# A change to a kernel

A Trainium2 kernel in raw Bass. Each change is traced through the code before it is run; then its result is given, and at the end why.

## The inputs

From the reference program:

~~~python
kernel_name = 'mk_seq_postln_d1_jaxref_r4_9dc92a'
_drawn_inputs = setup_inputs
def setup_inputs(seed: int=0):
    np.random.seed(seed)
    _w = jnp.asarray
    def _L0_attn_setup():
        import jax, jax.numpy as jnp
        import numpy as np
        D_MODEL = 256
        D_STATE = 64
        EXPAND = 2
        D_INNER = D_MODEL * EXPAND
        DT_RANK = 32
        B, L = (4, 1024)
        key = jax.random.key(seed)
        ks = jax.random.split(key, 8)
        s = lambda fan_in: 1.0 / np.sqrt(fan_in)
        return {'x': jax.random.normal(ks[0], (B, L, D_MODEL), dtype=jnp.float32), 'W_in': jax.random.uniform(ks[1], (2 * D_INNER, D_MODEL), minval=-s(D_MODEL), maxval=s(D_MODEL)), 'conv_w': jax.random.uniform(ks[2], (D_INNER, 1, 4), minval=-s(4), maxval=s(4)), 'conv_b': jax.random.uniform(ks[3], (D_INNER,), minval=-s(4), maxval=s(4)), 'W_x': jax.random.uniform(ks[4], (DT_RANK + 2 * D_STATE, D_INNER), minval=-s(D_INNER), maxval=s(D_INNER)), 'W_dt': jax.random.uniform(ks[5], (D_INNER, DT_RANK), minval=-s(DT_RANK), maxval=s(DT_RANK)), 'b_dt': jax.random.uniform(ks[6], (D_INNER,), minval=-s(DT_RANK), maxval=s(DT_RANK)), 'W_out': jax.random.uniform(ks[7], (D_MODEL, D_INNER), minval=-s(D_INNER), maxval=s(D_INNER))}
    _L0_attn_in = _L0_attn_setup()
    def _L0_ffn_setup():
        import jax, jax.numpy as jnp
        import numpy as np
        E = 16
        K = 4
        NG = 4
        TG = 2
        SCALE = 2.5
        NORM_TOPK = True
        H = 256
        I = 128
        SH_I = I * 2
        B, S = (2, 512)
        key = jax.random.key(seed)
        ks = jax.random.split(key, 9)
        def w(k, shape, fan_in):
            return jax.random.normal(k, shape, jnp.float32) * (1.0 / np.sqrt(fan_in))
        return {'hidden_states': jax.random.normal(ks[0], (B, S, H), jnp.float32), 'gate_w': w(ks[1], (E, H), H), 'gate_bias': jnp.zeros((E,), jnp.float32), 'Wg': w(ks[2], (E, I, H), H), 'Wu': w(ks[3], (E, I, H), H), 'Wd': w(ks[4], (E, H, I), I), 'Ws_g': w(ks[5], (SH_I, H), H), 'Ws_u': w(ks[6], (SH_I, H), H), 'Ws_d': w(ks[7], (H, SH_I), SH_I)}
    _L0_ffn_in = _L0_ffn_setup()
    _d = {'L0_attn_x': _L0_attn_in['x'], 'L0_attn_W_in': _L0_attn_in['W_in'], 'L0_attn_conv_w': _L0_attn_in['conv_w'], 'L0_attn_conv_b': _L0_attn_in['conv_b'], 'L0_attn_W_x': _L0_attn_in['W_x'], 'L0_attn_W_dt': _L0_attn_in['W_dt'], 'L0_attn_b_dt': _L0_attn_in['b_dt'], 'L0_attn_W_out': _L0_attn_in['W_out'], 'L0_ffn_gate_w': _L0_ffn_in['gate_w'], 'L0_ffn_gate_bias': _L0_ffn_in['gate_bias'], 'L0_ffn_Wg': _L0_ffn_in['Wg'], 'L0_ffn_Wu': _L0_ffn_in['Wu'], 'L0_ffn_Wd': _L0_ffn_in['Wd'], 'L0_ffn_Ws_g': _L0_ffn_in['Ws_g'], 'L0_ffn_Ws_u': _L0_ffn_in['Ws_u'], 'L0_ffn_Ws_d': _L0_ffn_in['Ws_d']}
    _x0 = _d['L0_attn_x']
    _d['L0_attn_x'] = jax.random.normal(jax.random.fold_in(jax.random.key(seed), 1), (2, 2048, 256), dtype=_x0.dtype)
    del _x0
    return _d
def setup_inputs(seed=0):
    import zlib
    import numpy as np
    out = dict(_drawn_inputs(seed))
    spreads = {'L0_ffn_gate_bias': (0.0, 0.1)}
    factors = {'L0_attn_W_x': 6.592, 'L0_attn_W_dt': 6.322, 'L0_attn_b_dt': 5.03}
    for name, (base, spread) in spreads.items():
        noise = np.random.default_rng([zlib.crc32(name.encode()), seed]).standard_normal(out[name].shape)
        drawn = base * np.exp(spread * noise) if base else spread * noise
        out[name] = jnp.asarray(drawn.astype(out[name].dtype))
    for name, factor in factors.items():
        out[name] = (out[name] * factor).astype(out[name].dtype)
    return out
~~~

## The kernel

This version passes the check below. Parts that the changes do not touch are left out, as marked.

~~~python
import concourse.bass as bass
from concourse import mybir
from contextlib import ExitStack
P = 128
F32 = mybir.dt.float32
F32R = mybir.dt.float32r
BF16 = mybir.dt.bfloat16
I32 = mybir.dt.int32
ALU = mybir.AluOpType
ACT = mybir.ActivationFunctionType
AX_X = mybir.AxisListType.X
EPS = 1e-5
SCALE = 2.5
TOP = 4
GROUPS_KEPT = 2
LOWEST = 3e38
RSQRT_MAGIC = float(0x5F3759DF)
NEWTON = 3
EXP_MAX = 2.0 ** 60
def mamba_moe(nc, x_tok, x_T, w_in_T, conv_w, conv_b, w_x_T, w_dt_T, b_dt, w_out_T,
              gate_w_T, gate_bias, wg_T, wu_T, wd_T, ws_g_T, ws_u_T, ws_d_T, out, seq_len):
    N, D = x_tok.shape
    DI = w_in_T.shape[1] // 2
    R = w_dt_T.shape[0]
    TAPS = conv_w.shape[2]
    E, _, I = wg_T.shape
    SH = ws_d_T.shape[0]
    T = 512
    NT = N // T
    SUB = T // P
    KD, KI, KS = D // P, DI // P, SH // P
    NG = 4
    EG = E // NG
    ROW = D + 2 * E
    HALVES = 2
    HT = NT // HALVES
    CAP = N // HALVES + P
    IDLE = E * CAP
    HALF = IDLE + P
    RING = 4
    HTILES = -(-(N // HALVES * TOP // P + E) // (SUB * RING)) * SUB * RING
    NTILES = HALVES * HTILES
    HALO = TAPS - 1
    x_buf = nc.dram_tensor("x_buf", (HALVES * HALF, ROW), F32).ap()
    y_buf = nc.dram_tensor("y_buf", (TOP * N, D), F32).ap()
    with ExitStack() as ctx:
        def sb(name, shape, dt=F32, scope=ctx):
            return scope.enter_context(nc.sbuf_tensor(name, shape, dt))
        def sem(name):
            return ctx.enter_context(nc.semaphore(name))
        psum = ctx.enter_context(nc.psum_tensor("psum", [P, 8, T], F32))
# ... lines 52 to 68 left out
        NORMED = N // HALVES // P
# ... lines 70 to 106 left out
        before = p1sb("before", [P, NG, NG])
# ... lines 108 to 165 left out
        def at_least_alone(eng, name, n):
            if isinstance(n, int):
                return at_least(eng, name, n)
            n = eng.to_reg(n)
            eng.wait_ge(s["ones_ready"], 1)
            eng.wait_ge(s[name], n)
        def at_least(eng, name, n):
            if isinstance(n, int) and n <= 0:
                return
            eng.wait_ge(s[name], n)
        TABLE_STEPS = 16
        def table_bank(h, i):
            at = (3 * SUB + 1) * E + i * HTILES
            return psum[0:1, (3, 5)[h], at:at + HTILES]
        NORM_STEPS = 4 + 3 * NEWTON
        NQ = NTILES // SUB
        def quad(j, u):
            return RING * j + u, u % RING, j + u // RING, u % 2
        def table_values(eng, table, q, most):
            return nc.values_load_multi_w_load_instructions(
                table[0:1, bass.ds(SUB * q, SUB)], engines=(eng.engine,), min_val=0, max_val=most,
                skip_runtime_bounds_check_because="the table is clamped to these bounds")[1]
        def quads_left(j):
            return RING if isinstance(j, int) and j == NB - 1 else 2 * RING
        def is_first(j, u):
            return isinstance(j, int) and j == 0 and u == 0
        HQ, HB = HTILES // SUB, HTILES // SUB // RING
        NB = HALVES * HB
        HG = HT
        assert HB > HG
        def half_of(j, u):
            return ((j if isinstance(j, int) else j.min_val) * RING + u) // HQ
        def group_of(j):
            return j - (NB - HG)
        def each_quad(eng, iteration):
            def body(j):
                for u in range(RING):
                    iteration(j, u)
# ... lines 204 to 211 left out
        def sums_beside(j):
            return (j if isinstance(j, int) else j.min_val) >= NB - HG
        LAG = 2
        def block_beside(j, u):
            first = isinstance(j, int) and j == NB - HG
            if not sums_beside(j) or first and u < LAG:
                return []
            return [(group_of(j) - (u < LAG), (u - LAG) % SUB)]
        blocks_behind = [(HG - 1, i) for i in range(SUB - LAG, SUB)]
        def y_left(eng, j, u):
            q, slot, turn, par = quad(j, u)
            if isinstance(q, int) and q < 0:
                return
            h = half_of(j, u)
            at_least(eng, f"y_sent{par}_{h}", 16 * SUB * (RING // 2 * (turn - h * HB) + slot // 2 + 1))
        def results_sent(eng, h):
            for par in range(2):
                at_least(eng, f"y_sent{par}_{h}", 16 * SUB * HQ // 2)
        def norm_blocks(k):
            return (0, SUB * HG) if k == 0 else (SUB * (HG + k - 1), SUB)
        def slots_of(g):
            n = g - HG
            return [((i + SUB) if n % 2 == 0 else i, n // 2 + 1 if n % 2 == 0 else HG + n // 2 + 1) for i in range(SUB)]
        def sum_of(g, i):
            return psum[:, 2 * (g - HG) + i // 2, (i % 2) * D:(i % 2 + 1) * D]
        PART = E // 4
        gu_parts = [slice(i * PART, (i + 1) * PART) for i in range(4)]
        d_parts = [slice(0, E // 2), slice(E // 2, E)]
        GU_POOL = 4
        CONV_DVE = KI // 2
        STEPS_DVE, STEPS_POOL = HALO * CONV_DVE, HALO * (KI - CONV_DVE)
        tap_out = [sg[:, 0, :], sg[:, 1, :], sh[:, 0, :], sh[:, 1, :], zs[:, 2, :], zs[:, 3, :]]
        assert len(tap_out) == STEPS_POOL
        def tap_added(eng, t, n):
            if isinstance(t, int) and not 0 < t < NT:
                return
            at_least(eng, "conv_step_pool", STEPS_POOL * t + n)
# ... lines 249 to 251 left out
        def _(sp_):
            sp_.dma_start(win_f, w_in_T.rearrange("(k p) n -> p k n", p=P)).then_inc(s["w_in_in"], 16)
            def load_x(t):
                at_least(sp_, "x_hi_done", t)
                at_least(sp_, "x_lo_done", t)
                sp_.dma_start(xT[:, :, :], x_T.rearrange("(k p) n -> p k n", p=P)[:, :, bass.ds(t * T, T)]) \
                   .then_inc(s["xT_in"], 16)
            def load_tok(t):
                at_least(sp_, "ln_in", 2 * t)
                sp_.dma_start(xtok, x_tok.rearrange("(n p) d -> p n d", p=P)[:, bass.ds(t * SUB, SUB), :]) \
                   .then_inc(s["xtok_in"], 16)
# ... lines 263 to 292 left out
            def pads(g):
                for first in table_values(sp_, pad_at, g, HALVES * HALF - P):
                    sp_.dma_start(x_buf[bass.ds(first, P), :], pad_row[:, :]).then_inc(s["pads_out"], 16)
            EQ = E // SUB
            assert HB - 1 >= EQ
            def rows_sent(h):
                at_least(sp_, "pads_out", 16 * (HALVES + (h + 1) * E))
                at_least(sp_, "sent", 16 * SUB * TOP * HT * (h + 1))
# ... lines 301 to 309 left out
            def load_results(g, i, u, n):
                at_least(sp_, f"y_used{u}", n - 1)
                sp_.dma_start(y_in[u][:, :, :], y_buf.rearrange("(k n p) d -> p n k d", k=TOP, p=P)
                              [:, bass.ds(SUB * g + i, 1), :, :].squeeze(1)).then_inc(s[f"y_in{u}"], 16)
            def load_tiles(j, u):
                q, slot, turn, _ = quad(j, u)
                if isinstance(j, int) and j == HB and u == 0:
                    rows_sent(1)
                    at_least(sp_, "table_done", 4)
# ... lines 319 to 322 left out
                for g, i in block_beside(j, u):
                    if isinstance(g, int) and g == 0 and i == 0:
                        results_sent(sp_, 0)
                    load_results(g, i, i, g + 1)
                if not isinstance(j, int) and j.min_val == 1 and u == RING - 1:
                    at_least(sp_, "pad_at_done", 2)
                    pads(EQ - 1 + j)
# ... lines 330 to 338 left out
        def _(pool):
# ... lines 340 to 362 left out
            def conv(t):
                for n in range(STEPS_POOL):
                    c = CONV_DVE + n // HALO
                    at_least(pool, "tap_done", STEPS_POOL * (t - 1) + n + 1)
                    if n % HALO:
                        tap_added(pool, t, n)
                    nc.gpsimd.tensor_tensor(xc[:, c, :], xc[:, c, :], tap_out[n], ALU.add) \
                             .then_inc(s["conv_step_pool"], 1)
# ... lines 371 to 377 left out
            def x_low(t):
                at_least(pool, "x_hi_done", t + 1)
                at_least(pool, "s1_mm", 2 * KI * t)
                nc.gpsimd.tensor_tensor(x_lo[:, :, :], xT[:, :, :], x_hi[:, :, :].bitcast(F32), ALU.subtract) \
                         .then_inc(s["x_lo_done"], 1)
# ... lines 383 to 393 left out
            def tile(t, first=False, more=True):
                conv(t + 1)
                gate_product(t + 1)
                if more:
                    x_low(t + 2)
                if not first:
                    send(t - 1)
# ... lines 401 to 413 left out
            def pair(g, i, u, n):
                at_least(pool, f"y_in{u}", 16 * n)
                nc.gpsimd.tensor_tensor(y_in[u][:, 0:2, :], y_in[u][:, 0:2, :], y_in[u][:, 2:4, :], ALU.add) \
                         .then_inc(s["y_paired"], 1)
            def send_results(j, u):
                q, slot, turn, par = quad(j, u)
                if sums_beside(j) and not (isinstance(j, int) and (group_of(j), u) in blocks_behind):
                    pair(group_of(j), u, u, group_of(j) + 1)
                at_least_alone(pool, "y_evac", q + 1)
# ... lines 423 to 432 left out
        def split_mm(pe, o, w_hi, w_lo, v_hi, v_lo, start, stop):
            pe.matmul(o, w_hi, v_hi, start=start, stop=False)
            pe.matmul(o, w_hi, v_lo, start=False, stop=False)
            return pe.matmul(o, w_lo, v_hi, start=False, stop=stop)
        @block.tensor
        def _(pe):
            def in_proj(t, chunks):
                for j in chunks:
                    if j == 0:
                        at_least(pe, "x_hi_done", t + 1)
                        at_least(pe, "x_lo_done", t + 1)
                    at_least(pe, "s1_evac", 2 * KI * t + j - 1)
                    for k in range(KD):
                        mm = split_mm(pe, psum[:, j % 2, :], win_hi[:, k, j * P:(j + 1) * P],
                                      win_lo[:, k, j * P:(j + 1) * P], x_hi[:, k, :], x_lo[:, k, :],
                                      k == 0, k == KD - 1)
                    mm.then_inc(s["s1_mm"], 1)
            def dt_in(t):
                at_least(pe, "dt_lo", t)
                for c in range(KI):
                    at_least(pe, "xc_done", KI * t + c + 1)
                    mm = pe.matmul(psum[0:2 * R, 2, :], wx[:, c, :], xc[:, c, :], start=c == 0, stop=c == KI - 1)
                mm.then_inc(s["wx_mm"], 1)
            def dt_out(t, chunks):
                at_least(pe, "dt_lo", t + 1)
                at_least(pe, "x1T_h", t)
                at_least(pe, "x1T_l", t)
                for c in chunks:
                    if c >= 2:
                        at_least(pe, "sp_done", KI * t + c - 1)
                    pe.matmul(psum[:, 4 + c % 2, :], wdt_hi[:, c * P:(c + 1) * P], dt[:, :], start=True, stop=False)
                    pe.matmul(psum[:, 4 + c % 2, :], wdt_lo[:, c * P:(c + 1) * P], dt[0:R, :],
                              start=False, stop=True).then_inc(s["wdt_mm"], 1)
            def out_proj(t):
                at_least(pe, "y_done", KI * (t + 1))
                for b in range(SUB):
                    o = psum[:, 4 + b // 2, (b % 2) * D:(b % 2 + 1) * D]
                    for c in range(KI):
                        mm = pe.matmul(o, m[:, c, b * P:(b + 1) * P], wout[:, c, :], start=c == 0, stop=c == KI - 1)
                    if b % 2:
                        mm.then_inc(s["wout_mm"], 1)
            def transposes(t):
                for b in range(SUB):
                    at_least(pe, "x1_done", SUB * t + b + 1)
                    for k in range(KD):
                        mm = pe.transpose(psum[:, 4 + k, b * P:(b + 1) * P], x1[:, b, k * P:(k + 1) * P], ident[:, :])
                mm.then_inc(s["xt_mm"], 1)
            def gate(t):
                at_least(pe, "x1T_h", t + 1)
                at_least(pe, "x1T_l", t + 1)
                at_least(pe, "gate_sum", t)
                for b in range(SUB):
                    r = slice(b * P, (b + 1) * P)
                    for k in range(KD):
                        o = psum[:, 3, b * 2 * E:(b + 1) * 2 * E]
                        pe.matmul(o, x1T_hi[:, k, r], gw_split[:, k, :], start=k == 0, stop=False)
                        mm = pe.matmul(o, x1T_lo[:, k, r], gw_split[:, k, :], start=False, stop=k == KD - 1)
                mm.then_inc(s["gate_mm"], 1)
            def shared_up(t, i):
                at_least(pe, "res_done", 2 * t)
                at_least(pe, "h_done", KS * t + i)
                for j in range(2):
                    c = slice(j * SH + i * P, j * SH + (i + 1) * P)
                    for k in range(KD):
                        mm = split_mm(pe, psum[:, 6 + j, :], wsgu_hi[:, k, c], wsgu_lo[:, k, c],
                                      x1T_hi[:, k, :], x1T_lo[:, k, :], k == 0, k == KD - 1)
                mm.then_inc(s["sgu_mm"], 1)
            def ranks(t):
                at_least(pe, "sel_done", t + 1)
                at_least(pe, "routed", t)
                for b in range(SUB):
                    o = psum[:, 3, (2 * SUB + b) * E:(2 * SUB + b + 1) * E]
                    pe.matmul(o, tri[:, :], sel16[:, b, :], start=True, stop=b == 0)
                    for q in range(b):
                        pe.matmul(o, ones[:, :], sel16[:, q, :], start=False, stop=q == b - 1)
                for b in range(SUB):
                    mm = pe.matmul(psum[:, 3, 3 * SUB * E:(3 * SUB + 1) * E], ones[:, :], sel16[:, b, :],
                                   start=b == 0, stop=b == SUB - 1)
                mm.then_inc(s["rank_mm"], 1)
            def shared_down(t):
                at_least(pe, "h_done", KS * (t + 1))
                for b in range(SUB):
                    o = psum[:, 6 + b // 2, (b % 2) * D:(b % 2 + 1) * D]
                    for c in range(KS):
                        mm = pe.matmul(o, sh[:, c, b * P:(b + 1) * P], wsd[:, c, :], start=c == 0, stop=c == KS - 1)
                    if b % 2:
                        mm.then_inc(s["sd_mm"], 1)
            def table_mm(h):
                at_least(pe, "table_step", TABLE_STEPS * (h + 1))
                for i, v in enumerate((tile_ef, tile_row)):
                    mm = pe.matmul(table_bank(h, i), v[:, :], ident[:, 0:HTILES], start=True, stop=True)
                mm.then_inc(s["table_mm"], 1)
            def tile(t, first=False, last=False):
                dt_out(t, range(0, 2))
                if not last:
                    in_proj(t + 1, range(0, KI))
                dt_out(t, range(2, KI))
                if not first:
                    shared_up(t - 1, 0)
                if not last:
                    in_proj(t + 1, range(KI, KI + 2))
                out_proj(t)
                if not last:
                    in_proj(t + 1, range(KI + 2, 2 * KI))
                if not first:
                    shared_up(t - 1, 1)
                if last:
                    table_mm(0)
                if not first and not last:
                    ranks(t - 1)
                if not last:
                    dt_in(t + 1)
                transposes(t)
                if last:
                    ranks(t - 1)
                if not first:
                    shared_down(t - 1)
                gate(t)
            pe.wait_ge(s["win_h"], 1)
            pe.wait_ge(s["win_l"], 1)
            in_proj(0, range(2 * KI))
            pe.wait_ge(s["w_x_in"], 32)
            dt_in(0)
            pe.wait_ge(s["wdt_h"], 1)
            pe.wait_ge(s["wdt_l"], 1)
            pe.wait_ge(s["w_out_in"], 16)
            pe.wait_ge(s["id_ready"], 1)
            pe.wait_ge(s["gw_h"], 1)
            pe.wait_ge(s["gw_l"], 1)
            tile(0, first=True)
            pe.wait_ge(s["tri_ready"], 1)
            pe.wait_ge(s["ones_ready"], 1)
            pe.wait_ge(s["wsgu_h"], 1)
            pe.wait_ge(s["wsgu_l"], 1)
            pe.wait_ge(s["w_sd_in"], 16)
            tile(1)
            with pe.Fori(2, NT - 1) as t:
                tile(t)
            tile(NT - 1, last=True)
            shared_up(NT - 1, 0)
            shared_up(NT - 1, 1)
            ranks(NT - 1)
            def tile_experts(q):
                return table_values(pe, tile_e, q, E - 1)
            def turn_x(j, u):
                q, slot, turn, par = quad(j, u)
                at_least(pe, f"tile_in{slot}", 16 * SUB * (turn + 1))
                for k in range(KD):
                    at_least(pe, "t_l", KD * (q - 1) + k + 1)
                    for i in range(SUB):
                        mm = pe.transpose(psum[:, 2 + k, i * P:(i + 1) * P],
                                          tiles_in[:, slot, i, k * P:(k + 1) * P], ident[:, :])
                    mm.then_inc(s["t_mm"], 1)
            def gate_up(j, u, experts):
                q, slot, turn, par = quad(j, u)
                at_least(pe, "t_l", KD * (q + 1))
                at_least(pe, "e_mul", SUB * q)
                for i, e in enumerate(experts):
                    o = psum[:, i // 2, (i % 2) * 2 * I:(i % 2 + 1) * 2 * I]
                    r = slice(i * P, (i + 1) * P)
                    for k in range(KD):
                        w_hi, w_lo = (w[:, bass.ds(e, 1), k, :].squeeze(1) for w in (ew_gu_hi, ew_gu_lo))
                        pe.matmul(o, t_hi[par][:, k, r], w_hi, start=k == 0, stop=False)
                        pe.matmul(o, t_hi[par][:, k, r], w_lo, start=False, stop=False)
                        mm = pe.matmul(o, t_lo[par][:, k, r], w_hi, start=False, stop=k == KD - 1)
                mm.then_inc(s["gu_mm"], 1)
            def turn_act(j, u):
                q, slot, turn, par = quad(j, u)
                at_least(pe, "e_mul", SUB * (q + 1))
                at_least(pe, "a_l", q)
                for i in range(SUB):
                    mm = pe.transpose(psum[:, 4, i * P:(i + 1) * P], e_act[:, i, :], ident[:, :])
                mm.then_inc(s["at_mm"], 1)
            def down(j, u, experts):
# ... lines 607 to 620 left out
            def iteration(j, u):
# ... lines 622 to 629 left out
                if u + 1 < left:
                    gate_up(j, u + 1, experts)
                if isinstance(j, int) and j == 0:
                    if u == 2:
                        table_mm(1)
# ... lines 635 to 655 left out
        def _(act):
            A = nc.scalar.activation
            def split_x(t):
                at_least(act, "xT_in", 16 * (t + 1))
                at_least(act, "s1_mm", 2 * KI * t)
                A(x_hi[:, :, :], xT[:, :, :], ACT.Copy).then_inc(s["x_hi_done"], 1)
# ... lines 662 to 692 left out
            def dt_high(t):
                at_least(act, "wx_mm", t + 1)
                at_least(act, "wdt_mm", KI * t)
                A(dt[:, :], psum[0:2 * R, 2, :], ACT.Copy).then_inc(s["dt_hi"], 1)
            def exps(t, chunks):
                for c in chunks:
                    at_least(act, "wdt_mm", KI * t + c + 1)
                    at_least(act, "y_done", KI * t)
                    A(sp[:, c, :], psum[:, 4 + c % 2, :], ACT.Exp, bias=dtbias[:, c:c + 1]).then_inc(s["exp_done"], 1)
            def logs(t, chunks):
                for c in chunks:
                    at_least(act, "exp_clamped", KI * t + c + 1)
                    A(sp[:, c, :], sp[:, c, :], ACT.Ln, bias=1.0).then_inc(s["ln_done"], 1)
            def x1T_high(t):
                at_least(act, "xt_mm", t + 1)
                at_least(act, "sgu_mm", KS * t)
                A(x1T_hi[:, :, :], psum[:, 4:4 + KD, :], ACT.Copy).then_inc(s["x1T_h"], 1)
            def gate_exp(t):
                at_least(act, "gate_sum", t + 1)
                A(score[:, :, :], score[:, :, :], ACT.Exp, scale=-1.0).then_inc(s["gate_exp"], 1)
            def shared_silu(t, i):
                at_least(act, "sgu_mm", KS * t + i + 1)
                tap_added(act, t + 2, i + 1)
                A(sg[:, i, :], psum[:, 6, :], ACT.Silu).then_inc(s["ssilu"], 1)
            def copy_row(t, row=row):
                at_least(act, "x1_done", SUB * (t + 1))
                if row is not row_end:
                    at_least(act, "sent", 16 * SUB * TOP * t)
                A(row[:, :, 0:D], x1[:, :, :], ACT.Copy).then_inc(s["row_x"], 1)
                A(res[:, bass.ds(t * SUB, SUB), :], x1[:, :, :], ACT.Copy, scale=2.0).then_inc(s["x1_twice"], 1)
            def weights_high(i):
                at_least(act, "raw_in", 16 * 3 * E)
                at_least(act, "s1_mm", 2 * KI * NT)
                at_least(act, "m_done", KI * NT)
                at_least(act, "wx_mm", NT)
                A(ew_gu_hi[:, gu_parts[i], :, :], raw_gu[:, gu_parts[i], :, :], ACT.Copy).then_inc(s["ew_hi"], 1)
            def tile(t, first=False, last=False, more=True):
                exps(t, range(0, 2))
                if not last:
                    conv_in(t + 1, range(0, 1))
                logs(t, range(0, 2))
                if not last:
                    conv_in(t + 1, range(1, KI))
                exps(t, range(2, KI))
                if not last:
                    taps_out(t + 1, range(0, 1))
                logs(t, range(2, KI))
                if not last:
                    taps_out(t + 1, range(1, STEPS_POOL))
                if last:
                    weights_high(0)
                if not first:
                    shared_silu(t - 1, 0)
                if last:
                    weights_high(1)
                if not last:
                    silu_z(t + 1, range(0, 2))
                if not first:
                    copy_row(t - 1)
                if last:
                    weights_high(2)
                if not last:
                    silu_xc(t + 1)
                    silu_z(t + 1, range(2, KI))
                if not first:
                    shared_silu(t - 1, 1)
                if last:
                    weights_high(3)
                if more:
                    split_x(t + 2)
                if not last:
                    dt_high(t + 1)
                nc.scalar.preload_act_table_set("natural_log_exp_and_others")
                x1T_high(t)
                if last:
                    copy_row(t, row_end)
                gate_exp(t)
# ... lines 770 to 800 left out
            def x_high(j, u, k):
                q, slot, turn, par = quad(j, u)
                at_least(act, "t_mm", KD * q + k + 1)
                at_least(act, "gu_mm", q - 1)
                A(t_hi[par][:, k, :], psum[:, 2 + k, :], ACT.Copy).then_inc(s["t_h"], 1)
            def gate_silu(j, u):
                q, slot, turn, par = quad(j, u)
                at_least(act, "gu_mm", q + 1)
                at_least(act, "e_mul", SUB * q)
                A(g_act[:, :, :], psum[:, 0:2, :].rearrange("p a (b i) -> p (a b) i", i=2 * I)[:, :, 0:I],
                  ACT.Silu).then_inc(s["g_silu"], 1)
            def act_high(j, u):
                q, slot, turn, par = quad(j, u)
                at_least(act, "at_mm", q + 1)
                at_least(act, "y_mm", q)
                A(a_hi[:, :], psum[:, 4, :], ACT.Copy).then_inc(s["a_h"], 1)
            def result(j, u):
                q, slot, turn, par = quad(j, u)
                at_least(act, "y_mm", q + 1)
                y_left(act, j, u - 2)
                A(y_out[par][:, :, :], psum[:, 6:8, :].rearrange("p a (b d) -> p (a b) d", d=D), ACT.Copy) \
                    .then_inc(s["y_evac"], 1)
# ... lines 823 to 852 left out
        def _(dve):
            V = nc.vector
            def f32(ap):
                return ap.bitcast(F32)
            def inverse_root(v, neg_half, half_bits, y, h, name, n):
                def then(ins):
                    nonlocal n
                    n = n + 1
                    ins.then_inc(s[name], 1)
                    dve.wait_ge(s[name], n)
# ... lines 863 to 871 left out
            def halo(t):
                at_least(dve, "conv_step", STEPS_DVE * t)
                at_least(dve, "conv_step_pool", STEPS_POOL * t)
                at_least(dve, "s1_evac", 2 * KI * (t - 1) + KI)
                V.tensor_scalar(xs[:, :, 0:HALO], xs[:, :, T:T + HALO], keep[:, bass.ds(t, 1)], None, ALU.mult) \
                 .then_inc(s["halo_done"], 1)
            def conv(t, chunks):
                for c in chunks:
                    for k in range(HALO):
                        n = STEPS_DVE * t + HALO * c + k
                        if k == 0:
                            at_least(dve, "s1_evac", 2 * KI * t + c + 1)
                            at_least(dve, "halo_done", t + 1)
                        elif c < CONV_DVE:
                            at_least(dve, "conv_step", n)
                        else:
                            at_least(dve, "conv_step_pool", n - STEPS_DVE)
                        V.scalar_tensor_tensor(xc[:, c, :], xs[:, c, k:k + T], taps[:, c, k:k + 1], xc[:, c, :],
                                               ALU.mult, ALU.add).then_inc(s["conv_step"] if c < CONV_DVE else s["conv_step_pool"], 1)
            def dt_low(t):
                at_least(dve, "dt_hi", t + 1)
                V.tensor_tensor(dt[R:2 * R, :], psum[R:2 * R, 2, :], f32(dt[R:2 * R, :]), ALU.subtract) \
                 .then_inc(s["dt_lo"], 1)
            def clamp(t, chunks):
                for c in chunks:
                    at_least(dve, "exp_done", KI * t + c + 1)
                    V.tensor_scalar(sp[:, c, :], sp[:, c, :], EXP_MAX, None, ALU.min).then_inc(s["exp_clamped"], 1)
            def softplus(t, chunks):
                for c in chunks:
                    at_least(dve, "ln_done", KI * t + c + 1)
                    V.scalar_tensor_tensor(sp[:, c, :], psum[:, 4 + c % 2, :], dtbias[:, c:c + 1], sp[:, c, :],
                                           ALU.add, ALU.max).then_inc(s["sp_done"], 1)
                for c in chunks:
                    at_least(dve, "sp_done", KI * t + c + 1)
                    at_least(dve, "m_done", KI * t + c + 1)
                    V.tensor_tensor(m[:, c, :], m[:, c, :], sp[:, c, :], ALU.mult).then_inc(s["y_done"], 1)
            def layer_norm(t):
                at_least(dve, "xtok_in", 16 * (t + 1))
                at_least(dve, "row_x", t)
                at_least(dve, "x1_twice", t)
                for h in range(2):
                    at_least(dve, "wout_mm", 2 * t + h + 1)
                    V.scalar_tensor_tensor(x1[:, 2 * h:2 * h + 2, :], xtok[:, 2 * h:2 * h + 2, :], 2.0,
                                           psum[:, 4 + h, :].rearrange("p (b d) -> p b d", d=D),
                                           ALU.mult, ALU.add).then_inc(s["ln_in"], 1)
                for b in range(SUB):
                    at_least(dve, "ln_in", 2 * t + b // 2 + 1)
                    V.bn_stats(stats[:, b, :], x1[:, b, :]).then_inc(s["bn"], 1)
                for b in range(SUB):
                    at_least_alone(dve, "bn", SUB * t + b + 1)
                    V.bn_aggr(mv[:, b, :], stats[:, b, :]).then_inc(s["bn_mv"], 1)
                dve.wait_ge(s["bn_mv"], SUB * (t + 1))
                n = NORM_STEPS * t
                V.tensor_scalar(var[:, :], mv[:, :, 1], EPS, None, ALU.add).then_inc(s["norm_step"], 1)
                dve.wait_ge(s["norm_step"], n + 1)
                inverse_root(var[:, :], neg_half[:, :], half_bits[:, :], rstd[:, :], newton[:, :], "norm_step", n + 1)
                for b in range(SUB):
                    V.tensor_scalar(x1[:, b, :], x1[:, b, :], mv[:, b, 0:1], rstd[:, b:b + 1],
                                    ALU.subtract, ALU.mult).then_inc(s["x1_done"], 1)
            def x1T_low(t):
                at_least(dve, "x1T_h", t + 1)
                V.tensor_tensor(x1T_lo[:, :, :], psum[:, 4:4 + KD, :], f32(x1T_hi[:, :, :]), ALU.subtract) \
                 .then_inc(s["x1T_l"], 1)
            def shared_act(t, i):
                at_least(dve, "ssilu", KS * t + i + 1)
                tap_added(dve, t + 2, KS + i + 1)
                at_least(dve, "sd_mm", 2 * t)
                V.tensor_tensor(sh[:, i, :], sg[:, i, :], psum[:, 7, :], ALU.mult).then_inc(s["h_done"], 1)
            def residual(t):
                for h in range(2):
                    at_least(dve, "sd_mm", 2 * t + h + 1)
                    at_least(dve, "x1_twice", t + 1)
                    r = res[:, bass.ds(t * SUB + 2 * h, 2), :]
                    V.tensor_tensor(r, r, psum[:, 6 + h, :].rearrange("p (b d) -> p b d", d=D), ALU.add) \
                     .then_inc(s["res_done"], 1)
            done = [0]
            STEPS = 45
            def step(ins, t, wait=True, alone=False):
                done[0] += 1
                ins.then_inc(s["route_step"], 1)
                if wait:
                    (at_least_alone if alone else at_least)(dve, "route_step", STEPS * t + done[0])
            def flat(ap):
                return ap.rearrange("p b e -> p (b e)")
            def route(t):
                done[0] = 0
                dve.wait_ge(s["gate_mm"], t + 1)
                V.tensor_reduce(score[:, :, :], psum[:, 3, 0:2 * SUB * E].rearrange("p (b i e) -> p b e i", i=2, e=E),
                                axis=AX_X, op=ALU.add).then_inc(s["gate_sum"], 1)
                dve.wait_ge(s["gate_exp"], t + 1)
                step(V.tensor_scalar(flat(sfc[:, :, :]), flat(score[:, :, :]), 1.0, None, ALU.add), t)
                step(V.reciprocal(flat(score[:, :, :]), flat(sfc[:, :, :])), t)
                step(V.tensor_tensor(sfc[:, :, :], score[:, :, :],
                                     gbias[:, :].unsqueeze(1).to_broadcast([P, SUB, E]), ALU.add), t)
                grp = flat(sfc[:, :, :]).rearrange("p (g j k) -> p g j k", j=2, k=2)
                mx, mn = (v[:, :, :, :].rearrange("p b g k -> p (b g) k") for v in (pmx, pmn))
                step(V.tensor_tensor(mx, grp[:, :, 0, :], grp[:, :, 1, :], ALU.max), t, False)
                step(V.tensor_tensor(mn, grp[:, :, 0, :], grp[:, :, 1, :], ALU.min), t)
                step(V.tensor_tensor(g1[:, :], mx[:, :, 0], mx[:, :, 1], ALU.max), t, False)
                step(V.tensor_tensor(g2[:, :], mx[:, :, 0], mx[:, :, 1], ALU.min), t, False)
                step(V.tensor_tensor(g3[:, :], mn[:, :, 0], mn[:, :, 1], ALU.max), t)
                step(V.tensor_tensor(g2[:, :], g2[:, :], g3[:, :], ALU.max), t)
                step(V.tensor_tensor(gsc[:, :], g1[:, :], g2[:, :], ALU.add), t)
            def pick(t):
                gs = gsc[:, :].rearrange("p (b g) -> p b g", g=NG)
                one, other = (gs.unsqueeze(a).to_broadcast([P, SUB, NG, NG]) for a in (3, 2))
                ca, cb = (v[:, :, :, :] for v in (cmp_a, cmp_b))
                step(V.tensor_tensor(ca, other, one, ALU.is_gt), t, False)
                step(V.tensor_tensor(cb, other, one, ALU.is_equal), t)
                step(V.tensor_tensor(cb, cb, before[:, :, :].unsqueeze(1).to_broadcast([P, SUB, NG, NG]), ALU.mult), t)
                step(V.tensor_tensor(ca, ca, cb, ALU.add), t)
                step(V.tensor_reduce(g1[:, :], ca.rearrange("p b g k -> p (b g) k"), axis=AX_X, op=ALU.add), t)
                step(V.tensor_scalar(gkeep[:, :], g1[:, :], float(GROUPS_KEPT), None, ALU.is_lt), t)
                step(V.tensor_scalar(gpen[:, :], gkeep[:, :], 1.0, LOWEST, ALU.subtract, ALU.mult), t, False)
                pk = picked[:, :, :].rearrange("p b (g j) -> p (b g) j", j=EG)
                sf = sfc[:, :, :].rearrange("p b (g j) -> p (b g) j", j=EG)
                step(V.tensor_tensor(pk, sf, gkeep[:, :].unsqueeze(2).to_broadcast([P, SUB * NG, EG]), ALU.mult), t)
                step(V.tensor_tensor(pk, pk, gpen[:, :].unsqueeze(2).to_broadcast([P, SUB * NG, EG]), ALU.add),
                     t, alone=True)
                for b in range(SUB):
                    step(V.max(top8[:, b, :], picked[:, b, :]), t, b == SUB - 1)
            def choose(t, row=row):
                fourth = top8[:, :, TOP - 1:TOP].to_broadcast([P, SUB, E])
                step(V.tensor_tensor(above[:, :, :], picked[:, :, :], fourth, ALU.is_gt), t, False)
                step(V.tensor_tensor(equal[:, :, :], picked[:, :, :], fourth, ALU.is_equal), t)
                step(V.tensor_reduce(nabove[:, :], above[:, :, :], axis=AX_X, op=ALU.add), t, False)
                step(V.tensor_tensor_scan(flat(posn[:, :, :]), flat(block_start[:, :, :]), flat(equal[:, :, :]), 0.0,
                                          ALU.mult, ALU.add), t)
                step(V.tensor_tensor(posn[:, :, :], posn[:, :, :],
                                     nabove[:, :].unsqueeze(2).to_broadcast([P, SUB, E]), ALU.add), t)
                step(V.scalar_tensor_tensor(posn[:, :, :], posn[:, :, :], float(TOP), equal[:, :, :],
                                            ALU.is_le, ALU.mult), t)
                step(V.tensor_tensor(sel[:, :, :], posn[:, :, :], above[:, :, :], ALU.add), t)
                V.tensor_copy(sel16[:, :, :], sel[:, :, :]).then_inc(s["sel_done"], 1)
                step(V.tensor_tensor(wsel[:, :, :], score[:, :, :], sel[:, :, :], ALU.mult), t, False)
                step(V.tensor_tensor_scan(flat(slots[:, :, :]), flat(ones_f[:, :, :]), flat(sel[:, :, :]), 0.0,
                                          ALU.mult, ALU.add), t)
                step(V.tensor_reduce(wsum[:, :], wsel[:, :, :], axis=AX_X, op=ALU.add), t)
                step(V.tensor_scalar(wsum[:, :], wsum[:, :], 1e-20, None, ALU.add), t)
                step(V.reciprocal(nabove[:, :], wsum[:, :]), t)
                if row is not row_end:
                    at_least(dve, "sent", 16 * SUB * TOP * t)
                step(V.scalar_tensor_tensor(row[:, :, D:D + E], wsel[:, :, :], SCALE,
                                            nabove[:, :].unsqueeze(2).to_broadcast([P, SUB, E]),
                                            ALU.mult, ALU.mult), t, False)
                step(V.scalar_tensor_tensor(row[:, :, D + E:ROW], slots[:, :, :], float(N),
                                            tok_row[:, :].unsqueeze(2).to_broadcast([P, SUB, E]),
                                            ALU.mult, ALU.add), t)
                step(V.tensor_scalar(tok_row[:, :], tok_row[:, :], float(T), None, ALU.add), t)
            def place(t, row_id=row_id):
                dve.wait_ge(s["rank_mm"], t + 1)
                rank = psum[:, 3, 2 * SUB * E:3 * SUB * E].rearrange("p (b e) -> p b e", e=E)
                c = t + t // HT
                before_t, behind_t = (counts[:, bass.ds(c + i, 1), :] for i in range(2))
                step(V.tensor_tensor(posn[:, :, :], rank, before_t.to_broadcast([P, SUB, E]), ALU.add), t)
                step(V.tensor_tensor(behind_t.squeeze(1), before_t.squeeze(1),
                                     psum[:, 3, 3 * SUB * E:(3 * SUB + 1) * E], ALU.add), t)
                step(V.scalar_tensor_tensor(posn[:, :, :], posn[:, :, :], 1.0, sel[:, :, :],
                                            ALU.add, ALU.mult), t, alone=True)
                for b in range(SUB):
                    step(V.max(pos8[:, b, :], posn[:, b, :]), t, b == SUB - 1)
                V.tensor_scalar(row_id[:, :, :], pos8[:, :, 0:TOP], 1.0, None, ALU.subtract).then_inc(s["routed"], 1)
                assert done[0] == STEPS, done[0]
            def table(h):
                n = [h * TABLE_STEPS]
                def then(ins):
                    n[0] += 1
                    ins.then_inc(s["table_step"], 1)
                    dve.wait_ge(s["table_step"], n[0])
                c = counts[:, h * (HT + 1) + HT, :]
                V.tensor_copy(pad_at[:, h * E:(h + 1) * E], c[0:1, :]).then_inc(s["pad_at_done"], 1)
                at_least(dve, "table_mm", h)
                then(V.scalar_tensor_tensor(ntile, c, -float(h * HALF), region[:, :], ALU.add, ALU.subtract))
                then(V.tensor_scalar(ntile_i[:, :], ntile, float(P - 1), None, ALU.add))
                then(V.tensor_scalar(ntile_i[:, :], ntile_i[:, :], P.bit_length() - 1, None, ALU.arith_shift_right))
                then(V.tensor_copy(ends[0][:, 8:8 + E], ntile_i[:, :]))
                then(V.tensor_scalar(row_step[:, :], ends[0][:, 8:8 + E], -float(P), float(CAP), ALU.mult, ALU.add))
                for i, d in enumerate((1, 2, 4, 8)):
                    a, b = ends[(0, 1, 2, 1)[i]], ends[(1, 2, 1, 2)[i]]
                    then(V.tensor_tensor(b[:, 8:8 + E], a[:, 8:8 + E], a[:, 8 - d:8 - d + E], ALU.add))
                then(V.tensor_tensor(is_past, tile_no[:, :].to_broadcast([P, E]), ends[2][:, 8:8 + E], ALU.is_ge))
                then(V.tensor_tensor(past_step, is_past, row_step[:, :], ALU.mult))
                then(V.tensor_reduce(tile_ef[:, :], is_past, axis=AX_X, op=ALU.add))
                then(V.tensor_scalar(tile_ef[:, :], tile_ef[:, :], float(E - 1), None, ALU.min))
                then(V.tensor_reduce(tile_row[:, :], past_step, axis=AX_X, op=ALU.add))
                then(V.scalar_tensor_tensor(tile_row[:, :], tile_no[:, :], float(P), tile_row[:, :], ALU.mult, ALU.add))
                then(V.tensor_scalar(tile_row[:, :], tile_row[:, :], float(IDLE), float(h * HALF), ALU.min, ALU.add))
                assert n[0] == TABLE_STEPS * (h + 1), n[0]
            def table_out(h):
                at_least(dve, "table_mm", h + 1)
                for i, v in enumerate((tile_e, tile_at)):
                    V.tensor_copy(v[:, h * HTILES:(h + 1) * HTILES], table_bank(h, i)).then_inc(s["table_done"], 1)
            def weights_low(i):
                at_least(dve, "ew_hi", i + 1)
                at_least(dve, "wout_mm", 2 * NT)
                r = gu_parts[i]
                V.tensor_tensor(ew_gu_lo[:, r, :, :], raw_gu[:, r, :, :], f32(ew_gu_hi[:, r, :, :]), ALU.subtract) \
                 .then_inc(s["ew_lo"], 1)
            def tile(t, first=False, last=False, more=True):
                if not last:
                    halo(t + 1)
                if not first:
                    route(t - 1)
                clamp(t, range(0, 2))
                if not first:
                    pick(t - 1)
                softplus(t, range(0, 2))
                if not last:
                    conv(t + 1, range(0, 1))
                clamp(t, range(2, KI))
                softplus(t, range(2, KI))
                if not last:
                    conv(t + 1, range(1, 2))
                if not first:
                    shared_act(t - 1, 0)
                    if last:
                        table(0)
                    if not last:
                        choose(t - 1)
                layer_norm(t)
                if not first:
                    shared_act(t - 1, 1)
                    if last:
                        table_out(0)
                        choose(t - 1)
                    place(t - 1)
                if not last:
                    dt_low(t + 1)
                x1T_low(t)
                if not first:
                    residual(t - 1)
            dve.wait_ge(s["win_h"], 1)
            V.tensor_tensor(win_lo[:, :, :], win_f, f32(win_hi[:, :, :]), ALU.subtract).then_inc(s["win_l"], 1)
            V.memset(keep[:, :], 1.0).then_inc(s["keep_one"], 1)
            V.memset(xs[:, :, T:T + HALO], 0.0).then_inc(s["keep_one"], 1)
            dve.wait_ge(s["keep_one"], 2)
            for t in range(0, NT, seq_len // T):
                V.memset(keep[:, t:t + 1], 0.0).then_inc(s["keep_ready"], 1)
            V.memset(ones_f[:, :, :], 1.0).then_inc(s["pre_zero"], 1)
            V.memset(block_start[:, :, 1:E], 1.0).then_inc(s["pre_zero"], 1)
            V.memset(block_start[:, :, 0:1], 0.0).then_inc(s["pre_zero"], 1)
            for v in ends:
                V.memset(v[:, 0:8], 0.0).then_inc(s["pre_zero"], 1)
            dve.wait_ge(s["keep_ready"], N // seq_len)
            dve.wait_ge(s["consts_in"], 64)
            halo(0)
            conv(0, range(KI))
            dve.wait_ge(s["wdt_h"], 1)
            V.tensor_tensor(wdt_lo[:, :], wdt_f[0:R, :], f32(wdt_hi[0:R, :]), ALU.subtract).then_inc(s["wdt_l"], 1)
            dt_low(0)
            dve.wait_ge(s["gw_h"], 1)
            V.tensor_tensor(gw_lo, gw[:, :, :], f32(gw_hi), ALU.subtract).then_inc(s["gw_l"], 1)
            dve.wait_ge(s["wsgu_h"], 1)
            V.tensor_tensor(wsgu_lo[:, :, :], wsgu_f, f32(wsgu_hi[:, :, :]), ALU.subtract).then_inc(s["wsgu_l"], 1)
            dve.wait_ge(s["before_ready"], 1)
            dve.wait_ge(s["const_ready"], 5)
            dve.wait_ge(s["pre_zero"], 3 + len(ends))
            tile(0, first=True)
            tile(1)
            with dve.Fori(2, NT - 2) as t:
                tile(t)
            tile(NT - 2, more=False)
            tile(NT - 1, last=True, more=False)
            for i in range(GU_POOL, len(gu_parts)):
                weights_low(i)
            route(NT - 1)
            shared_act(NT - 1, 0)
            pick(NT - 1)
            choose(NT - 1, row_end)
            shared_act(NT - 1, 1)
            place(NT - 1, row_id_end)
            def tile_experts(q):
                return table_values(dve, tile_e, q, E - 1)
            def x_low(j, u, k):
                q, slot, turn, par = quad(j, u)
                at_least(dve, "t_h", KD * q + k + 1)
                V.tensor_tensor(t_lo[par][:, k, :], psum[:, 2 + k, :], f32(t_hi[par][:, k, :]), ALU.subtract) \
                 .then_inc(s["t_l"], 1)
            def weigh(j, u):
                q, slot, turn, par = quad(j, u)
                up = psum[:, 0:2, :].rearrange("p a (b i) -> p (a b) i", i=2 * I)
                experts = tile_experts(q)
                at_least(dve, "g_silu", q + 1)
                at_least(dve, "at_mm", q)
                for i, e in enumerate(experts):
                    V.scalar_tensor_tensor(e_act[:, i, :], g_act[:, i, :], tiles_in[:, slot, i, bass.ds(D + e, 1)],
                                           up[:, i, I:2 * I], ALU.mult, ALU.mult).then_inc(s["e_mul"], 1)
                return experts
            def result_rows(j, u, experts):
                q, slot, turn, par = quad(j, u)
                y_left(dve, j, u - RING)
                for i, e in enumerate(experts):
                    V.tensor_copy(y_id[slot][:, i:i + 1], tiles_in[:, slot, i, bass.ds(D + E + e, 1)]) \
                     .then_inc(s["y_id_done"], 1)
            def act_low(j, u):
                q, slot, turn, par = quad(j, u)
                at_least(dve, "a_h", q + 1)
                V.tensor_tensor(a_lo[:, :], psum[:, 4, :], f32(a_hi[:, :]), ALU.subtract).then_inc(s["a_l"], 1)
            def block_sum(g, i, u, n):
                x2 = res[:, bass.ds(SUB * g + i, 1), :].squeeze(1)
                y = y_in[u]
                if isinstance(g, int) and (g, i) in blocks_behind:
                    at_least(dve, f"y_in{u}", 16 * n)
                    V.tensor_tensor(y[:, 0:2, :], y[:, 0:2, :], y[:, 2:4, :], ALU.add).then_inc(s["y_paired_dve"], 1)
                    at_least(dve, "y_paired_dve", blocks_behind.index((g, i)) + 1)
                else:
                    at_least(dve, "y_paired", SUB * g + i + 1)
                V.tensor_tensor(y[:, 0, :], y[:, 0, :], y[:, 1, :], ALU.add).then_inc(s["y_summed"], 1)
                at_least(dve, "y_summed", SUB * g + i + 1)
                V.tensor_tensor(x2, x2, y[:, 0, :], ALU.add).then_inc(s[f"y_used{u}"], 1)
                at_least_alone(dve, f"y_used{u}", n)
                V.bn_stats(o_stats[:, bass.ds(SUB * g + i, 1), :].squeeze(1), x2).then_inc(s["o_bn"], 1)
            def norm(k):
                first, n = norm_blocks(k)
                steps = NORM_STEPS * k
                for i in range(n):
                    at_least(dve, "o_bn", first + i + 1)
                    V.bn_aggr(o_mv[:, i, :], o_stats[:, i, :]).then_inc(s["o_agg"], 1)
                at_least(dve, "o_agg", first + n)
                V.tensor_scalar(o_var[:, 0:n], o_mv[:, 0:n, 1], EPS, None, ALU.add).then_inc(s["o_norm"], 1)
                dve.wait_ge(s["o_norm"], steps + 1)
                if k >= 2:
                    at_least(dve, "o_done", sum(norm_blocks(k - 2)))
                rstd, shift = o_rstd[k % 2][:, 0:n], o_shift[k % 2][:, 0:n]
                inverse_root(o_var[:, 0:n], o_neg_half[:, 0:n], o_half_bits[:, 0:n], rstd, o_newton[:, 0:n],
                             "o_norm", steps + 1)
                V.scalar_tensor_tensor(shift, o_mv[:, 0:n, 0], -1.0, rstd, ALU.mult, ALU.mult) \
                 .then_inc(s["o_ready"], 1)
            def iteration(j, u):
                experts = weigh(j, u)
                if is_first(j, u):
                    table(1)
                if u + 2 < quads_left(j):
                    for k in range(KD):
                        x_low(j, u + 2, k)
                if is_first(j, u):
                    residual(NT - 1)
                act_low(j, u)
                result_rows(j, u, experts)
                if isinstance(j, int) and j == 0:
                    if u == RING - 1:
                        table_out(1)
                for g, i in block_beside(j, u):
                    block_sum(g, i, i, g + 1)
            def down_low(i):
                at_least(dve, "ew_hi", len(gu_parts) + i + 1)
                r = d_parts[i]
                V.tensor_tensor(ew_d_lo[:, r, :], raw_d[:, r, :], f32(ew_d_hi[:, r, :]), ALU.subtract) \
                 .then_inc(s["ew_lo"], 1)
# ... lines 1221 to 1236 left out
_ORDER = ("x_tok x_T w_in_T conv_w conv_b w_x_T w_dt_T b_dt w_out_T gate_w_T gate_bias "
          "wg_T wu_T wd_T ws_g_T ws_u_T ws_d_T").split()
def kernel(L0_attn_x, L0_attn_W_in, L0_attn_conv_w, L0_attn_conv_b, L0_attn_W_x, L0_attn_W_dt, L0_attn_b_dt,
# ... lines 1240 to 1269 left out
    for name in _ORDER:
        a = np.ascontiguousarray(laid[name])
        arrays[f"in_{name}"] = a
        args.append(nc.dram_tensor(f"in_{name}", a.shape, mb.dt.from_np(a.dtype), kind="ExternalInput").ap())
    out = nc.dram_tensor("out_dram", x.shape, mb.dt.from_np(x.dtype), kind="ExternalOutput").ap()
# ... lines 1275 to 1278 left out
~~~

## The check

Each version is built for the chip and then run in the instruction-level simulator with its race detector on. The run must end, and the outputs must be finite and agree with the reference within bounds. A version can fail by a data race, a semaphore race, a deadlock, NaN or inf, wrong values, a read of memory that it has not written, or a refusal by the build. The simulator fills memory that was never written with NaN and refuses most reads of bytes that still belong to an earlier tile. The race detector takes semaphore waits and drains, with what follows from them, as order. Queue order serves between TensorE's matmuls and transposes, except in the row-tile case below; on another engine it does not order a compute instruction's write after an earlier compute instruction's read, whatever the distance. It also counts as data races, when nothing orders them, two engines on one PSUM bank and 32-partition quadrant, reads included; two matmuls from different row tiles of one tiling mode into one bank and quadrant; and two Pool instructions in which different Q7 cores both read or both write the same 16 partitions, the cores being counted from each operand's start partition. A wait on an engine's compute instruction covers its earlier compute instructions. Most reads of SBUF or PSUM bytes last written under another tensor's name are refused, padding included.

## Change 1, to the kernel above

~~~diff
--- before.py
+++ after.py
@@ -526,8 +526,10 @@
                 dt_out(t, range(0, 2))
                 if not last:
                     in_proj(t + 1, range(0, KI))
+                if last:
+                    shared_up(t - 1, 0)
                 dt_out(t, range(2, KI))
-                if not first:
+                if not first and not last:
                     shared_up(t - 1, 0)
                 if not last:
                     in_proj(t + 1, range(KI, KI + 2))
@@ -1070,18 +1072,22 @@
             def tile(t, first=False, last=False, more=True):
                 if not last:
                     halo(t + 1)
-                if not first:
+                if not first and not last:
                     route(t - 1)
                 clamp(t, range(0, 2))
-                if not first:
+                if not first and not last:
                     pick(t - 1)
                 softplus(t, range(0, 2))
+                if last:
+                    route(t - 1)
                 if not last:
                     conv(t + 1, range(0, 1))
                 clamp(t, range(2, KI))
                 softplus(t, range(2, KI))
                 if not last:
                     conv(t + 1, range(1, 2))
+                if last:
+                    pick(t - 1)
                 if not first:
                     shared_act(t - 1, 0)
                     if last:
~~~

### Trace

1. The diff, hunk by hunk.
   - PE `tile`: for `last`, `shared_up(t - 1, 0)` moves ahead of `dt_out(t, range(2, KI))`. It writes PSUM banks 6 and 7, reads x1T_hi/x1T_lo, waits on res_done and h_done, and increments sgu_mm.
   - DVE `tile`, first part: for `last`, `route(t - 1)` moves from before `clamp(t, range(0, 2))` to after `softplus(t, range(0, 2))`. It reads bank 3, writes score and sfc, increments gate_sum and route_step, and waits on gate_mm and gate_exp.
   - DVE `tile`, second part: for `last`, `pick(t - 1)` moves to after both softplus calls. It uses gsc, picked and top8.

2. Sizes: x is (2, 2048, 256), so N = 4096, T = 512 and NT = 8. DI = 512 gives KI = 4, and SH = 256 gives KS = 2. Only t = 7 takes the new branch; tiles 0 to 6 keep their order.

3. PE hunk: can `shared_up(6, 0)` stand earlier? It waits `res_done` >= 12 and `h_done` >= 12. residual(5) and shared_act(5, 1) both run in DVE tile(6), giving res_done 2*6 = 12 and h_done 2*6 = 12. Neither depends on DVE tile(7). The operands x1T_hi/x1T_lo of tile 6 were already awaited on this queue by gate(6) (`x1T_h` >= 7, `x1T_l` >= 7). The moved matmuls use banks 6 and 7, while the dt_out around them uses 4 and 5. On PE, the move closes.

4. The next writer of x1T_hi is `x1T_high(7)`, which waits `sgu_mm` >= 14. That needs both chunks of shared_up(6), and shared_up(6, 1) stays where it was. So the overwrite is still ordered after those reads. The bank 6 and 7 readers, shared_silu(6, 0) and shared_act(6, 0), wait on sgu_mm and ssilu as before.

5. DVE counters: does the move renumber route_step? `route` sets `done[0] = 0`, and pick, choose and place then follow in the same relative order. No other user of `step` lies between them, since table uses table_step. So STEPS = 45 still holds for tile 6.

6. Question: who needs what route(6) produces, and is anything in front of route(6) behind that consumer? route begins with `dve.wait_ge(s["gate_mm"], t + 1)`, then its tensor_reduce does `.then_inc(s["gate_sum"], 1)`. route(0) to route(5) run in DVE tiles 1 to 6, so gate_sum is 6 when DVE enters tile(7). The 7th increment can come only from route(6).

7. The consumer is ACT's `gate_exp(t)`: `at_least(act, "gate_sum", t + 1)`. It is the printed last call in ACT `tile(t)`. For t = 6 it waits gate_sum >= 7. ACT `tile(7)` comes after it and begins with `exps(t, range(0, 2))`, whose first instruction increments exp_done to 4*7 + 1 = 29. The Trainium skill says that ScalarE's queue is strict FIFO, so the exps of tile 7 cannot pass the wait of gate_exp(6). The ACT lines calling tile are left out; each call still runs its body in that order.

8. DVE in tile(7) now: `halo` is skipped for last, and so is the first `route`. The first instruction is `clamp(7, range(0, 2))` with `at_least(dve, "exp_done", KI * t + c + 1)`, that is exp_done >= 29. Through tile 6, exp_done reached 28. Its 29th increment sits behind gate_exp(6), which needs gate_sum 7, which needs route(6), which now sits behind this clamp on DVE.

9. Can another path raise either count? gate_sum is incremented in printed code only in route, and exp_done only in exps. The remaining omitted DVE text lies inside inverse_root or after the expert helpers, so it cannot help before tile(7). Before the change route(6) came first: gate_mm 7 comes from PE gate(6), which needs only gate_sum >= 6 and x1T of tile 6, and ACT could then go on. The cycle is new.

10. Other engines: PE runs dt_out(7) chunks 0 and 1 and shared_up(6, 0), then meets `sp_done` >= 4*7 + 1 = 29 for chunk 2. That needs softplus(7, 0), behind the same clamp. The early shared_up therefore does not break the ring.

11. pick(6) moved after softplus has its inputs gsc and sfc from route(6), earlier on DVE with route_step waits, and choose still follows it. It adds no fault of its own.

12. Weighing: the PE move and the pick move hold. Moving route(6) behind clamp(7) closes a DVE–ACT ring, exp_done 29 against gate_sum 7, on every schedule. No race or bad value is seen ahead of it. The forecast is that the run stops with DVE in clamp(7) and ACT in gate_exp(6).

Verdict before the run: it deadlocks (chance of passing: 2 in 100).

### Result

The version deadlocked.

~~~text
DeadlockException: Deadlock detected!
simulate(): machine quiescent with 47 timeline(s) still parked — deadlock:
  core 0 I-1513: parked on SemWait { wait: SyncWait { sync_type: semaphore, id: 179, ant_name: Some("ew_hi"), wait_mode: sem_ge_imm, wait_value: Some(1), wait_reg: None }, receive_overhead_ns: 35 }
  core 0 I-155: parked on SemWait { wait: SyncWait { sync_type: semaphore, id: 176, ant_name: Some("pad_at_done"), wait_mode: sem_ge_imm, wait_value: Some(1), wait_reg: None }, receive_overhead_ns: 0 }
  core 0 I-2730: parked on SemWait { wait: SyncWait { sync_type: semaphore, id: 146, ant_name: Some("sp_done"), wait_mode: sem_ge_imm, wait_value: Some(29), wait_reg: None }, receive_overhead_ns: 29 }
[cut]
~~~

## Trying a fix

Steps 6 to 8 found this ring. The printed `sp_done` 29 is PE's wait in `dt_out(7, range(2, KI))`, as step 10 has it; the DVE and ACT waits are cut. `route(6)` must again precede `clamp(7, range(0, 2))`, whose `exp_done` 29 stands behind `gate_exp(6)`.

~~~diff
--- before.py
+++ after.py
@@ -1073,5 +1073,5 @@
                 if not last:
                     halo(t + 1)
-                if not first and not last:
+                if not first:
                     route(t - 1)
                 clamp(t, range(0, 2))
@@ -1079,6 +1079,4 @@
                     pick(t - 1)
                 softplus(t, range(0, 2))
-                if last:
-                    route(t - 1)
                 if not last:
                     conv(t + 1, range(0, 1))
~~~

`route(6)` again raises `gate_sum` to 7 before DVE waits for `exp_done` 29, so ACT passes `gate_exp(6)` and the ring is open. The early `shared_up(6, 0)` and the late `pick(6)` stay. `res_done` and `h_done` both reach 12 in DVE `tile(6)`, and the 45 routing steps keep their order. The remaining risk is that buffers sharing bytes in left-out lines relied on the old place of `pick(6)`; this seems small. Chance of passing: 94 in 100.

The patched version passed the check.

The run confirms that the ring is open and that the early `shared_up(6, 0)` and the late `pick(6)` pass together; the patched version was not run on a chip. The patch cures the fault. It gives up the late place of all of `route(6)`, though only its `gate_mm` wait and first reduction need stand before the clamp. The forecast's risk of shared bytes was a guess at left-out lines; no fault came of it.

## Why change 1 failed

The rule comes from the code's waits, with the ScalarE and VectorE queues strict FIFO, as the Trainium skill states: an increment that another engine awaits may not stand behind a wait which that engine can satisfy only later in its own queue. Before the change, `route(t - 1)` stood ahead of `clamp(t, range(0, 2))` in every tile after the first, and that protected these lines. A chip would hang too, since these are the kernel's own semaphores.

The trace in hindsight. The trace's verdict was right, and steps 6 to 8 decided it. Step 10 derived the PE wait that the message prints. Recounted: `res_done` 2*6 = 12, `h_done` 2*6 = 12, `sgu_mm` 2*7 = 14. Step 9 rested partly on where the left-out DVE lines lie; the runs bear it out. The judgements of steps 3, 4 and 11 that the early `shared_up` and the late `pick` are sound are borne out in the simulator: the patched version keeps both moves.

To carry over. When a block on an in-order engine is moved behind a wait, list every semaphore the block increments and check whether the engine that must satisfy that wait is itself held, earlier in its queue, on one of them, directly or through other engines.
